# A change to a kernel

A Trainium2 kernel in raw Bass. Each change is traced through the code before it is run; then its result is given, and at the end why.

## The inputs

From the reference program:

~~~python
kernel_name = 'mk_seq_preln_d1_jaxref_r4_6215c9'
~~~

The reference program's inputs, by name, type and shape:

~~~text
L0_attn_x: float32 [8, 1024, 256]
L0_attn_in_proj_w: float32 [1024, 256]
L0_attn_conv_w: float32 [512, 512, 4]
L0_attn_conv_b: float32 [512]
L0_attn_dt_w: float32 [512, 512]
L0_attn_dt_b: float32 [512]
L0_attn_A_log: float32 [512, 16]
L0_attn_D: float32 [512]
L0_attn_B_w: float32 [16, 512]
L0_attn_C_w: float32 [16, 512]
L0_attn_out_w: float32 [256, 512]
L0_ffn_gate_w: float32 [8, 256]
L0_ffn_w_gate: float32 [8, 256, 352]
L0_ffn_w_up: float32 [8, 256, 352]
L0_ffn_w_down: float32 [8, 352, 256]
L0_ffn_sw_gate: float32 [256, 352]
L0_ffn_sw_up: float32 [256, 352]
L0_ffn_sw_down: float32 [352, 256]
L0_ffn_shared_gate_w: float32 [1, 256]
~~~

## The kernel

This version passes the check below. Parts that the changes do not touch are left out, as marked.

~~~python
from contextlib import ExitStack
import concourse.bass as bass
from concourse import mybir
F32 = mybir.dt.float32
F32R = mybir.dt.float32r
I32 = mybir.dt.int32
U32 = mybir.dt.uint32
ALU = mybir.AluOpType
ACT = mybir.ActivationFunctionType
AX = mybir.AxisListType
BATCH, SEQ, DM = 8, 1024, 256
DI, NS, TAPS = 512, 16, 4
EXPERTS, HID = 8, 352
TOK = BATCH * SEQ
P = 128
TC = 256
CHUNKS = TOK // TC
PER_SEQ = SEQ // TC
NT = TC // P
KM = DM // P
KD = DI // P
FFNS = EXPERTS + 1
HB = 3
HROWS = [P, P, HID - 2 * P]
UNITS = HB
PICKS = 2
TILE = TC
CAP = TOK + TILE
TILES = TOK * PICKS // TILE + EXPERTS
XG_ROWS = EXPERTS * CAP + TILE
OUT_ROWS = TOK + TILE
HALO = TAPS - 1
NEAR = 4
PIECES = NS // NEAR
THRING = 2 * HB
VRING = 8
RING = 4
V_BANKS = 3
MUL_LEAD, DECAY_LEAD = 5, 3
PASSES = [(0, 0), (0, 1), (1, 0)]
BY_POOL = [0, 2, 4, 6, 8, 10, 12]
ROW = DM + 4
ID_COL, W_COL = DM, DM + 1
LN_EPS, STATE_EPS, DT_MIN, CLIP = 1e-5, 1e-6, 1e-4, 5.0
CLIP_EXP = 0.006737946999085467
EVACS, PROJ_USES, POST_USES = 4, 8, 6
HEAD = 1
class Chunk:
    def __init__(self, quad, pos):
        self.quad, self.pos = quad, pos
        self.par = pos % 2
        self.pair = quad * 2 + pos // 2
        self.index = quad * 4 + pos
    def plus(self, n):
        k = self.pos + n
        return Chunk(self.quad + k // 4, k % 4)
    def fixed(self):
        return isinstance(self.index, int)
def wait(eng, sem, value):
    if not isinstance(value, int) or value > 0:
        eng.wait_ge(sem, value)
GU_SLOT, GATE_SLOT = [11, 12, 13], [12, 13, 14]
MIX_SLOT = 1
CONV_SLOT, Z_SLOT = [0, 1, 3, 4], [9, 10]
def pool_products(n):
    return sum(1 for m in BY_POOL if m < n)
def dve_products(n):
    return n - pool_products(n)
def units_of(slot, slots):
    return [u for u in range(UNITS) if slots[u] == slot]
def build(nc, x, wx, wconv, wz, wdt, wbc, wout, conv_b, dt_b, d_skip, a_log, wgate, wgu, wd, out):
    x_v = x.rearrange("(c k p) d -> c p k d", p=P, k=NT)
    out_v = out[0:TOK, :].rearrange("(c k p) d -> c p k d", p=P, k=NT)
    xg = nc.dram_tensor("x_by_expert", [XG_ROWS, ROW], F32, kind="Internal").ap()
    b_scratch = nc.dram_tensor("b_scratch", [2, 2 * NS, TC], F32, kind="Internal").ap()
    ctx = ExitStack()
    with ctx:
        def sb(name, shape, dt=F32):
            return ctx.enter_context(nc.sbuf_tensor(name, shape, dt))
        def sem(name):
            return ctx.enter_context(nc.semaphore(name))
        w_gu = sb("w_gu", [P, KM, 2 * HID])
        w_dn = sb("w_dn", [P, HB, DM])
        w_conv = [sb(f"w_conv{i}", [P, TAPS, KM, DI], F32R) for i in range(2)]
        w_z = [sb(f"w_z{i}", [P, KM, DI], F32R) for i in range(2)]
        w_dt = sb("w_dt", [P, KD, DI])
        w_bc = sb("w_bc", [P, KD, 2 * NS])
        w_out = sb("w_out", [P, KD, DM])
        w_rt = sb("w_rt", [P, KM, FFNS])
        ident = sb("ident", [P, P])
        diag_d = sb("diag_d", [P, KD, P])
        vec = sb("vec", [P, 3, KD])
        a_raw = sb("a_raw", [P, KD, NS])
        a_exp = sb("a_exp", [P, KD, NS])
        neg_a = sb("neg_a", [P, KD, NS])
        a_max = sb("a_max", [P, 2])
        a_flag = sb("a_flag", [P, 1], I32)
        upper = sb("upper", [P, P])
        ones = sb("ones", [P, P])
        zeros = sb("zeros", [P, NT, ROW])
        step_i = sb("step_i", [P, TILES], I32)
        step_f = sb("step_f", [P, TILES])
        eps_col = sb("eps_col", [P, 1])
        neg_half = sb("neg_half", [P, NT])
        iota_i = sb("iota_i", [P, EXPERTS], I32)
        half_b = sb("half_b", [P, KD])
        two_col = sb("two_col", [P, 1])
        chunk_col = sb("chunk_col", [P, 1])
        minus_one = sb("minus_one", [P, NT])
        ln_eps = sb("ln_eps", [P, NT])
        iota_f = sb("iota_f", [P, EXPERTS])
# ... lines 112 to 182 left out
        banks = [ctx.enter_context(nc.psum_tensor(f"bank{i}", [P, 512], F32)) for i in range(8)]
        tr_bank, pr_bank, o_bank, v_bank = banks[0:2], banks[2:4], banks[4], banks[5:8]
        def gu_bank(c, u, tiled):
            return v_bank[(c.par + u) % 2] if tiled else pr_bank[1] if u == 1 else o_bank
        def dn_bank(tiled):
            return v_bank[2] if tiled else pr_bank[0]
        def units_out(c, u):
            return c.index * UNITS + u + 1 + 1 + HEAD
# ... lines 191 to 268 left out
        RSTD_STEPS = 4
        NORM_STEPS = NT + NT - 1
        POST_STEPS = 1 + NT + (NT - 1) + (NT - 1) + NT + 2
        EARLY_LOADS, SMALL_LOADS = 7, 4
        def v_slot(n, h):
            return v_bank[(2 * n + h) % V_BANKS]
        def halves(c, n):
            return (c.index * NS + n) * 2
        def products(c, n):
            return c.index * len(BY_POOL) + pool_products(n), (c.index * dve_products(NS) + dve_products(n)) * 2
        def kept(c, n):
            before_c = c.quad * 3 + min(c.pos, 3)
            return before_c * len(BY_POOL) + pool_products(n), (before_c * dve_products(NS) + dve_products(n)) * 2
        def before(c, n, h):
            k = 2 * n + h
            if k >= V_BANKS:
                return c, (k - V_BANKS) // 2, (k - V_BANKS) % 2
            last = [m for m in range(2 * NS) if m % V_BANKS == k][-1]
            return c.plus(-1), last // 2, last % 2
        def hid_slot(c, u):
            return (u + c.par * UNITS) % THRING
        def run(body):
# ... lines 291 to 299 left out
            for n in range(CHUNKS - 4, CHUNKS + 1):
                c = c0.plus(n)
                body(c if n < CHUNKS else None, c.plus(-1), c.plus(1) if n + 1 < CHUNKS else None,
                     c.plus(2) if n + 2 < CHUNKS else None)
            body.before_tiles()
            for pos in range(4):
                body.tile(Chunk(0, pos), False)
            for t in range(4, TILES):
                body.tile(c0.plus(t), t == TILES - 1)
        def counted(t):
            return Chunk(t.quad + CHUNKS // 4, t.pos)
        def late_of(post):
            return None if not post or (post.fixed() and post.index == 0) else post.plus(-1)
        LAST = Chunk(0, 0).plus(CHUNKS - 1)
        class Phases:
            def before_tiles(self):
                pass
        block = ctx.enter_context(nc.Block())
        @block.sync
        def _(sp):
            def sp_wait(sem_, value):
                wait(sp, sem_, value)
                sp.sem_inc(sp_settled, 1)
            def load_x(c):
                sp_wait(pr_ready, c.plus(-2).index * PROJ_USES + 1)
                sp.dma_start(x_in[c.par][:, :, :], x_v[c.index, :, :, :]).then_inc(x_loaded[c.par], 16)
            def load_res(c):
                sp_wait(x1_stored[c.par], c.pair * 16 + 16)
                sp.dma_start(x1[c.par][:, :, :], x_v[c.index, :, :, :]).then_inc(res_loaded, 16)
            def write_b(c):
                sp_wait(b_ready, c.index + 1)
                sp_wait(b_loaded[0], c.plus(-1).index * 32)
                sp_wait(b_loaded[1], c.plus(-1).index * 32)
                for p in range(PIECES):
                    sp_wait(c_loaded[p], c.plus(-1).index * 16)
                sp.dma_start(b_scratch[c.par, :, :], b_row[:, :]).then_inc(b_written, 16)
            def load_b(c, p):
                sp_wait(b_written, c.index * 16 + 16)
                sp_wait(v_mul, c.index * NS + NEAR * (p - 1))
                src = b_scratch[c.par, NEAR * p:NEAR * (p + 1), :].rearrange("n t -> (n t)") \
                    .partition_broadcast(P)
                sp.dma_start(b_all[p % 2][:, :, :].rearrange("p n t -> p (n t)"), src) \
                  .then_inc(b_loaded[p % 2], 16)
            def load_c(c, p):
                sp_wait(b_written, c.index * 16 + 16)
                by_pool, by_dve = products(c.plus(-1), NEAR * (p + 1))
                if BY_POOL:
                    sp_wait(pool_product, by_pool)
                sp_wait(dve_product, by_dve)
                src = b_scratch[c.par, NS + NEAR * p:NS + NEAR * (p + 1), :].rearrange("n t -> (n t)") \
                    .partition_broadcast(P)
                sp.dma_start(c_all[p][:, :, :].rearrange("p n t -> p (n t)"), src).then_inc(c_loaded[p], 16)
            def store(c):
                sp_wait(mix_done, c.index + 1 + HEAD)
                sp.dma_start(out_v[c.index, :, :, :], x1[c.par][:, :, :]).then_inc(x1_stored[c.par], 16)
            class Body(Phases):
                eng = sp
                def start(self):
# ... lines 358 to 379 left out
                    for p in range(PIECES - 1):
                        load_c(Chunk(0, 0), p)
                def __call__(self, scan, post, proj, norm):
                    if norm:
                        load_x(norm)
                    if scan:
                        load_c(scan, PIECES - 1)
                        load_b(scan, 2)
                        load_b(scan, 3)
                    if late_of(post):
                        store(late_of(post))
                    if scan:
                        load_res(scan)
                    if proj:
                        write_b(proj)
                        load_b(proj, 0)
                        load_b(proj, 1)
                        for p in range(PIECES - 1):
                            load_c(proj, p)
                def before_tiles(self):
                    store(LAST)
                    sp.wait_ge(tab_ready, 1)
                    for e in range(EXPERTS):
                        row = sp.value_load(tab_zero[0:1, e:e + 1], min_val=0, max_val=XG_ROWS - TILE)
                        sp.dma_start(xg_rows(row), zeros[:, :, :]).then_inc(zero_done, 16)
                    sp.wait_ge(zero_done, 16 * EXPERTS)
                    for i in range(2):
                        sp.wait_ge(scat_done[i], CHUNKS // 2 * PICKS * NT * 16 + 16)
                    self.load_tokens(Chunk(0, 0))
                def load_tokens(self, t):
                    row = sp.value_load(tab[0:1, 1, bass.ds(t.index, 1)], min_val=0, max_val=XG_ROWS - TILE)
                    sp_wait(o_ready, POST_USES * CHUNKS + t.index - 1)
                    sp_wait(ids_ready, t.index - 1)
                    sp.dma_start(xt[t.par], xg_rows(row)).then_inc(xt_loaded[t.par], 16)
                def tile(self, t, last):
                    e = sp.value_load(tab[0:1, 0, bass.ds(t.index, 1)], min_val=0, max_val=EXPERTS)
                    sp_wait(gu_ready, (counted(t).index - 1) * UNITS)
                    sp.dma_start(t_gu[t.par], wgu[bass.ds(e, 1), :, :, :].rearrange("a p k n -> (a p) k n")) \
                      .then_inc(gu_loaded[t.par], 16)
                    if not last:
                        self.load_tokens(t.plus(1))
                    sp_wait(dn_ready, counted(t).index + HEAD)
                    sp.dma_start(t_dn[t.par], wd[bass.ds(e, 1), :, :, :].rearrange("a p k n -> (a p) k n")) \
                      .then_inc(dn_loaded[t.par], 16)
            def xg_rows(row):
                return xg[bass.ds(row, TILE), :].rearrange("(k p) d -> p k d", p=P)
# ... lines 426 to 429 left out
        def _(pe):
            mm = nc.tensor.matmul
            def transposes(bank, tiles):
                for n, tile in enumerate(tiles):
                    last = nc.tensor.transpose(bank[:, n * P:(n + 1) * P], tile, ident[:, :])
                return last
            def proj_norm(c):
                pe.wait_ge(xn_ready, c.index * NT + NT)
                wait(pe, zs_done, c.index * NT - 1)
                transposes(pr_bank[0], [x_in[c.par][:, k, b * P:(b + 1) * P] for b in range(KM) for k in range(NT)]) \
                    .then_inc(pr_ready, 1)
# ... lines 441 to 457 left out
            def proj_dt(c, half):
                pe.wait_ge(evac, c.index * EVACS + 3 + half)
                for j in range(2):
                    col = (2 * half + j) * P
                    for b in range(KD):
                        last = mm(pr_bank[half][:, j * TC:(j + 1) * TC], w_dt[:, b, col:col + P],
                                  uT[c.par][:, b, :], start=(b == 0), stop=(b == KD - 1))
                last.then_inc(pr_ready, 1)
            def proj_bc(c):
                pe.wait_ge(evac, c.index * EVACS + 3)
                for b in range(KD):
                    last = mm(pr_bank[1][0:2 * NS, 0:TC], w_bc[:, b, :], uT[c.par][:, b, :], start=(b == 0),
                              stop=(b == KD - 1))
                last.then_inc(pr_ready, 1)
            def proj_z(c, k):
                pe.wait_ge(dt_ready, c.index * NT + k + 1)
                if c.fixed() and c.index == 0:
                    pe.wait_ge(comp_done, TAPS * KM + 1)
                    pe.wait_ge(low_done, TAPS * KM + 1)
                for n, (b, (x_part, w_part)) in enumerate((b, q) for b in range(KM) for q in PASSES):
                    last = mm(pr_bank[k][:, :], xnT[x_part][:, b, HALO + k * P:HALO + (k + 1) * P],
                              w_z[w_part][:, b, :], start=(n == 0), stop=(n == KM * len(PASSES) - 1))
                last.then_inc(pr_ready, 1)
            def skip(c):
                wait(pe, y_ready, c.index * NT)
                for k in range(NT):
                    for b in range(KD):
                        mm(tr_bank[k][:, b * P:(b + 1) * P], uT[c.par][:, b, k * P:(k + 1) * P], diag_d[:, b, :],
                           start=(b == 0), stop=False, skip_group_check=True)
            def state_transpose(c, n):
                by_pool, by_dve = products(c, n + 1)
                if n in BY_POOL:
                    pe.wait_ge(pool_product, by_pool)
                else:
                    pe.wait_ge(dve_product, by_dve)
                for k in range(NT):
                    for b in range(KD):
                        last = mm(tr_bank[k][:, b * P:(b + 1) * P], v[n % VRING][:, b, k * P:(k + 1) * P], ident[:, :],
                                  is_transpose=True, start=False, stop=(n == NS - 1), skip_group_check=True)
                last.then_inc(tr_ready, 1)
            def post_y(c, h):
                pe.wait_ge(y_ready, c.index * NT + NT)
                wait(pe, o_free, c.index * POST_USES + h + HEAD)
                if h == 0:
                    pe.wait_ge(h_ready, units_out(c.plus(-1), 2))
                transposes(o_bank, [y_tok[:, k, b * P:(b + 1) * P]
                                    for b in (2 * h, 2 * h + 1) for k in range(NT)]).then_inc(o_ready, 1)
            def post_out(c):
                pe.wait_ge(o_free, c.index * POST_USES + 2 + HEAD)
                for k in range(NT):
                    for b in range(KD):
                        last = mm(o_bank[:, k * DM:(k + 1) * DM], yT[:, b, k * P:(k + 1) * P], w_out[:, b, :],
                                  start=(b == 0), stop=(b == KD - 1))
                last.then_inc(o_ready, 1)
            def post_norm(c):
                pe.wait_ge(xn2_ready, c.index * NT + NT)
                pe.wait_ge(o_free, c.index * POST_USES + 3 + HEAD)
                transposes(o_bank, [xn2[c.par][:, k, b * P:(b + 1) * P] for b in range(KM) for k in range(NT)]) \
                    .then_inc(o_ready, 1)
            def post_route(c):
                pe.wait_ge(o_free, c.index * POST_USES + 4 + HEAD)
                for k in range(NT):
                    for b in range(KM):
                        last = mm(o_bank[:, k * FFNS:(k + 1) * FFNS], xn2T[:, b, k * P:(k + 1) * P], w_rt[:, b, :],
                                  start=(b == 0), stop=(b == KM - 1))
                last = mm(o_bank[:, NT * FFNS:NT * FFNS + EXPERTS], ones[0:1, :], iota_f[0:1, :], start=True, stop=True)
                last.then_inc(o_ready, 1)
            def post_rank(c):
                pe.wait_ge(hot_ready, c.index + 1)
                pe.wait_ge(o_free, c.index * POST_USES + 5 + HEAD)
                for k in range(NT + 1):
                    place = o_bank[:, k * EXPERTS:(k + 1) * EXPERTS]
                    mm(place, ones[0:1, :], base[0:1, :], start=True, stop=False)
                    for b in range(min(k + 1, NT)):
                        for n in range(PICKS):
                            last = mm(place, (upper if b == k else ones)[:, :], hot[:, n, b, :], start=False,
                                      stop=(b == min(k, NT - 1) and n == PICKS - 1))
                last.then_inc(o_ready, 1)
            def gate_up(c, u, w, xT, tiled):
# ... lines 537 to 541 left out
                elif u == 1:
                    pe.wait_ge(zs_done, (min(c.index + 3, CHUNKS) if c.fixed() else c.index + 3) * NT)
                else:
                    pe.wait_ge(h_ready, units_out(c, 0))
                rows = HROWS[u]
# ... lines 547 to 552 left out
            def shared_down(c):
                if c.fixed() and c.index + 4 > CHUNKS:
                    pe.wait_ge(zs_done, CHUNKS * NT)
                else:
                    pe.wait_ge(xn_low, c.index + 4)
                down(c, w_dn, False)
            def down(c, w, tiled):
                pe.wait_ge(h_ready, c.index * UNITS + HB + 1 + HEAD)
                pe.wait_ge(mix_done, c.index + HEAD)
                for k in range(NT):
                    for m in range(HB):
                        rows = HROWS[m]
                        last = mm(dn_bank(tiled)[:, k * DM:(k + 1) * DM],
                                  hid[0:rows, hid_slot(c, m), k * P:(k + 1) * P], w[0:rows, m, :],
                                  start=(m == 0), stop=(m == HB - 1))
                last.then_inc(dn_ready, 1)
            def tile_transpose(t):
                pe.wait_ge(xt_loaded[t.par], t.pair * 16 + 16)
                pe.wait_ge(o_free, CHUNKS * POST_USES + t.index + HEAD)
                transposes(o_bank, [xt[t.par][:, k, b * P:(b + 1) * P] for b in range(KM) for k in range(NT)]) \
                    .then_inc(o_ready, 1)
            def project(c, slot):
                if slot in CONV_SLOT:
                    n = CONV_SLOT.index(slot)
                    proj_conv(c, n // 2, n % 2)
                if slot == 5:
                    proj_bc(c)
                if slot in (6, 7):
                    proj_dt(c, slot - 6)
                if slot in Z_SLOT:
                    proj_z(c, Z_SLOT.index(slot))
            class Body(Phases):
                eng = pe
                def start(self):
# ... lines 587 to 605 left out
                    for slot in range(NS):
                        project(Chunk(0, 0), slot)
                    proj_norm(Chunk(0, 1))
                def __call__(self, scan, post, proj, norm):
                    for slot in range(NS):
                        if slot == 0 and post:
# ... lines 612 to 615 left out
                        if post and slot in (1, 2):
                            post_y(post, slot - 1)
                        if slot == 2 and scan:
                            skip(scan)
                        if slot > 0 and slot % 2 == 0 and scan:
                            state_transpose(scan, slot - 2)
                            state_transpose(scan, slot - 1)
                        if post and slot == 3:
                            post_out(post)
# ... lines 625 to 628 left out
                        if post and slot == 10:
                            post_rank(post)
                        if proj:
                            project(proj, slot)
                        if norm and slot == 13:
                            proj_norm(norm)
                        if post:
                            for u in units_of(slot, GU_SLOT):
                                gate_up(post, u, w_gu, xn2T, False)
                def before_tiles(self):
                    shared_down(LAST)
                    tile_transpose(Chunk(0, 0))
# ... lines 641 to 653 left out
                def tile_down(self, t):
                    pe.wait_ge(dn_loaded[t.par], t.pair * 16 + 16)
                    down(counted(t), t_dn[t.par], True)
            run(Body())
        @block.scalar
        def _(act):
            af = nc.scalar.activation
            def decays(c, n):
                if n == 0:
                    act.wait_ge(dt_ready, c.index * NT + NT)
                wait(act, half_ready, halves(c, n - RING + 1))
                for b in range(KD):
                    last = af(da[n % RING][:, b, :], dt[c.par][:, b, :], ACT.Exp, scale=neg_a[:, b, n:n + 1])
                last.then_inc(da_ready, 1)
            def add_eps(c, n, h):
                act.wait_ge(v_mul, c.index * NS + n + 1)
                c_, n_, h_ = before(c, n, h)
                if n_ in BY_POOL:
                    wait(act, half_ready, halves(c_, n_) + h_ + 1)
                elif not (c.fixed() and c.index == 0 and c_ is not c):
                    if c_.pos != 3:
                        act.wait_ge(dve_kept, kept(c_, n_)[1] + h_ + 1)
                    else:
                        act.wait_ge(dve_product, products(c_, n_)[1] + h_ + 1)
                af(v_slot(n, h)[:, :], v[n % VRING][:, 2 * h:2 * h + 2, :].rearrange("p b t -> p (b t)"), ACT.Identity,
                   bias=eps_col[:, 0:1]).then_inc(v_ready, 1)
            def keep_last(c, n):
                act.wait_ge(half_ready, halves(c, n + 1))
                af(carry[:, n, :], v[n % VRING][:, :, TC - 1], ACT.Copy).then_inc(carry_done, 1)
            def normed(dst, src, scale, shift, ready):
                for k in range(NT):
                    af(dst[:, k, 0:DM], src[:, k, :], ACT.Identity, scale=scale[:, k:k + 1],
                       bias=shift[:, k:k + 1]).then_inc(ready, 1)
            def norm_apply(c):
                act.wait_ge(p_rstd_ready, (c.index + 1) * RSTD_STEPS)
                normed(x_in[c.par], x_in[c.par], p_rstd, p_shift, xn_ready)
            def take_normed(c):
                act.wait_ge(pr_ready, c.index * PROJ_USES + 1)
                wait(act, xn_low, c.index)
                for part in xnT:
                    tail = part[:, :, TC:TC + HALO] if c.pos else halo_zero[:, :, :]
                    af(part[:, :, 0:HALO], tail, ACT.Copy).then_inc(halo_done, 1)
                act.wait_ge(halo_done, c.index * 2 + 2)
                af(xnT[0][:, :, HALO:HALO + TC], pr_bank[0][:, :].rearrange("p (b t) -> p b t", b=KM), ACT.Copy) \
                    .then_inc(evac, 1)
            def project(c, slot):
                done = c.index * PROJ_USES
                if slot in (2, 5):
                    h = slot // 3
                    act.wait_ge(pr_ready, done + 2 + h)
                    for j in range(2):
                        b = 2 * h + j
                        last = af(uT[c.par][:, b, :], pr_bank[1 - h][:, j * TC:(j + 1) * TC], ACT.Identity,
                                  bias=vec[:, 0, b:b + 1])
                    last.then_inc(evac, 1)
                if slot in (7, 8):
                    h = slot - 7
                    act.wait_ge(pr_ready, done + 5 + h)
                    for j in range(2):
                        b = 2 * h + j
                        block_ = pr_bank[h][:, j * TC:(j + 1) * TC]
                        last = af(block_, block_, ACT.Tanh, scale=0.5, bias=half_b[:, b:b + 1])
                    last.then_inc(sig_ready, 1)
                if slot == 6:
                    act.wait_ge(pr_ready, done + 4)
                    wait(act, b_written, c.index * 16)
                    af(b_row[:, :], pr_bank[1][0:2 * NS, 0:TC], ACT.Copy).then_inc(evac, 1)
                    act.wait_ge(evac, (c.index + 1) * EVACS)
                    act.sem_inc(b_ready, 1)
                if slot in (10, 11):
                    k = slot - 10
                    act.wait_ge(pr_ready, done + 7 + k)
                    wait(act, y_ready, c.index * NT - NT)
                    af(zs[c.par][:, k, :], pr_bank[k][:, :], ACT.Tanh, scale=0.5).then_inc(zt_ready, 1)
            def finish(c, slot):
                if slot in (1, 2):
                    h = slot - 1
                    act.wait_ge(o_ready, c.index * POST_USES + h + 1)
                    af(yT[:, 2 * h:2 * h + 2, :], o_bank[:, :].rearrange("p (b t) -> p b t", b=2), ACT.Copy) \
                        .then_inc(o_free, 1)
                if slot == 5:
                    act.wait_ge(o_rstd_ready, (c.index + 1) * RSTD_STEPS)
                    act.wait_ge(scat_done[c.par], c.pair * PICKS * NT * 16 + 16)
                    normed(xn2[c.par], x1[c.par], o_rstd, o_shift, xn2_ready)
                if slot == 7:
                    act.wait_ge(o_ready, c.index * POST_USES + 4)
                    af(xn2T[:, :, :], o_bank[:, :].rearrange("p (b t) -> p b t", b=KM), ACT.Copy).then_inc(o_free, 1)
                if slot == 10:
                    act.wait_ge(top_ready, c.index + 1)
                    wait(act, second_done, c.index)
                    for k in range(NT):
                        af(r_exp[:, 0, k:k + 1], top[:, k, 0:1], ACT.Exp, scale=-1.0, bias=top[:, k, 1:2])
                    af(r_exp[:, 1, :], lg[:, :, EXPERTS], ACT.Exp, scale=-1.0).then_inc(r_exp_ready, 1)
                    act.wait_ge(r_exp_ready, c.index + 1)
                    af(r_den[:, :, :], r_exp[:, :, :], ACT.Identity, scale=2.0, bias=two_col[:, 0:1]) \
                        .then_inc(r_den_ready, 1)
                if slot == 11:
                    wait(act, token_done, c.index)
                    af(xn2[c.par][:, :, ID_COL].bitcast(U32), token_f[:, :], ACT.Copy).then_inc(id_ready, 1)
                    act.wait_ge(id_ready, c.index + 1)
                    af(token_f[:, :], token_f[:, :], ACT.Identity, bias=chunk_col[:, 0:1]).then_inc(token_done, 1)
                if slot == 12:
                    act.wait_ge(dest_f_ready, c.index + 1)
                    af(dest[c.par][:, :], dest_f[:, :], ACT.Copy).then_inc(dest_ready, 1)
            def gate(c, u, tiled):
                rows = HROWS[u]
                bank = gu_bank(c, u, tiled)
                act.wait_ge(gu_ready, c.index * UNITS + u + 1)
                act.wait_ge(dn_ready, c.index + HEAD)
                af(hid[0:rows, hid_slot(c, u), :], bank[0:rows, 0:TC], ACT.Tanh, scale=0.5).then_inc(th_ready, 1)
            class Body(Phases):
                eng = act
                def start(self):
                    act.wait_ge(w_small, 16 * SMALL_LOADS)
                    af(a_exp[:, :, :], a_raw[:, :, :], ACT.Exp).then_inc(a_exp_done, 1)
                    for n in range(TAPS * KM):
                        if n == TAPS:
                            norm_apply(Chunk(0, 0))
                        if n < TAPS * KM - 1:
                            act.wait_ge(comp_mm, n + 1)
                        if n == TAPS * KM - 1:
                            act.wait_ge(pool_const, 11)
                            take_normed(Chunk(0, 0))
                            act.wait_ge(comp_mm, n + 1)
                        af(w_conv[0][:, n // KM, n % KM, :], banks[n][:, :], ACT.Copy).then_inc(comp_done, 1)
                    act.wait_ge(w_early, 16 * EARLY_LOADS)
                    af(w_z[0][:, :, :], raw_z, ACT.Copy).then_inc(comp_done, 1)
                    act.wait_ge(dve_const, 3)
                    norm_apply(Chunk(0, 1))
                    for slot in range(NS):
                        project(Chunk(0, 0), slot)
                        if slot == 8:
                            decays(Chunk(0, 0), 0)
                    add_eps(Chunk(0, 0), 0, 0)
                    add_eps(Chunk(0, 0), 0, 1)
                    decays(Chunk(0, 0), 1)
                    add_eps(Chunk(0, 0), 1, 0)
                    decays(Chunk(0, 0), 2)
                    take_normed(Chunk(0, 1))
                def __call__(self, scan, post, proj, norm):
                    def ahead(n):
                        return (None, 0) if not scan else (scan, n) if n < NS else (proj, n - NS)
                    for slot in range(NS):
                        c, n = ahead(slot + DECAY_LEAD)
                        if c:
                            decays(c, n)
                        c, n = ahead(slot + 1)
                        if c:
                            add_eps(c, n, 1)
                        if post:
                            finish(post, slot)
                        if proj:
                            project(proj, slot)
                        if norm and slot == 4:
                            norm_apply(norm)
                        if post:
                            for u in units_of(slot, GATE_SLOT):
                                gate(post, u, False)
                        if norm and slot == 14:
                            take_normed(norm)
                        if scan and slot in BY_POOL and scan.pos != 3:
                            keep_last(scan, slot)
                        c, n = ahead(slot + 2)
                        if c:
                            add_eps(c, n, 0)
                def before_tiles(self):
                    self.turned(Chunk(0, 0))
                def turned(self, t):
                    act.wait_ge(o_ready, CHUNKS * POST_USES + t.index + 1)
                    af(xtT[t.par], o_bank[:, :].rearrange("p (b t) -> p b t", b=KM), ACT.Copy).then_inc(o_free, 1)
                def tile(self, t, last):
                    c = counted(t)
                    gate(c, 0, True)
                    if not last:
                        self.turned(t.plus(1))
                    gate(c, 1, True)
                    if not (t.fixed() and t.index == 0):
                        self.tile_out(t.plus(-1))
                    gate(c, 2, True)
                    if last:
                        self.tile_out(t)
                def tile_out(self, t):
                    act.wait_ge(dn_ready, counted(t).index + 2 + HEAD)
                    if not (t.fixed() and t.pair == 0):
                        act.wait_ge(sent[t.par], t.pair * NT * 16)
                    act.wait_ge(ids_ready, t.index + 1)
                    for k in range(NT):
                        last = af(yt[t.par][:, k, :], dn_bank(True)[:, k * DM:(k + 1) * DM], ACT.Copy,
                                  scale=wts[t.pos][:, k:k + 1])
                    last.then_inc(yt_ready, 1)
                    act.wait_ge(yt_ready, t.index + 1)
                    act.sem_inc(mix_done, 1)
            run(Body())
        @block.gpsimd
        def _(pool):
            def dt_times_u(c):
                if c.fixed() and c.index == 0:
                    pool.wait_ge(dtu_ready, 1)
                    return
                pool.wait_ge(dt_ready, c.index * 2 + 2)
                wait(pool, v_mul, c.index * NS)
                nc.gpsimd.tensor_tensor(out=dtu[:, :, :], in0=dt[c.par][:, :, :], in1=uT[c.par][:, :, :],
                                        op=ALU.mult).then_inc(dtu_ready, 1)
                pool.wait_ge(dtu_ready, c.index + 1)
            def c_times_state(c, n):
                pool.wait_ge(half_ready, halves(c, n + 1))
                if c.pos != 3:
                    pool.wait_ge(carry_done, kept(c, n + 1)[0])
                pool.wait_ge(c_loaded[n // NEAR], c.index * 16 + 16)
                row = c_all[n // NEAR][:, n % NEAR:n % NEAR + 1, :].to_broadcast([P, KD, TC])
                s = v[n % VRING][:, :, :]
                nc.gpsimd.tensor_tensor(out=s, in0=s, in1=row, op=ALU.mult).then_inc(pool_product, 1)
            def b_times_dtu(c, n):
                piece = n // NEAR
                if n == 0:
                    dt_times_u(c)
                if n % NEAR == 0:
                    pool.wait_ge(b_loaded[piece % 2], (c.index * 2 + piece // 2 + 1) * 16)
                wait(pool, tr_ready, c.index * NS + n - VRING + 1)
                row = b_all[piece % 2][:, n % NEAR:n % NEAR + 1, :].to_broadcast([P, KD, TC])
                nc.gpsimd.tensor_tensor(out=v[n % VRING][:, :, :], in0=dtu[:, :, :], in1=row, op=ALU.mult) \
                    .then_inc(v_mul, 1)
            def rstd(out, var, mv, shift, ready, done, c):
                pool.wait_ge(ready, c.index + 1)
                nc.gpsimd.tensor_tensor(out=var[:, :], in0=mv[:, :, 1], in1=ln_eps[:, :], op=ALU.add) \
                    .then_inc(done, 1)
                pool.wait_ge(done, c.index * RSTD_STEPS + 1)
                nc.gpsimd.tensor_tensor(out=out[:, :], in0=var[:, :], in1=neg_half[:, :], op=ALU.pow) \
                    .then_inc(done, 1)
                pool.wait_ge(done, c.index * RSTD_STEPS + 2)
                nc.gpsimd.tensor_tensor(out=shift[:, :], in0=mv[:, :, 0], in1=out[:, :], op=ALU.mult) \
                    .then_inc(done, 1)
                pool.wait_ge(done, c.index * RSTD_STEPS + 3)
                nc.gpsimd.tensor_tensor(out=shift[:, :], in0=shift[:, :], in1=minus_one[:, :], op=ALU.mult) \
                    .then_inc(done, 1)
            def second_weight(c):
                pool.wait_ge(scat_done[c.par], c.pair * PICKS * NT * 16 + 16 + NT * 16)
                w = xn2[c.par][:, :, W_COL]
                nc.gpsimd.tensor_tensor(out=w, in0=w, in1=r_exp[:, 0, :], op=ALU.mult).then_inc(second_done, 1)
            def scatter(c, n):
                if n == 0:
                    pool.wait_ge(dest_ready, c.index + 1)
                    pool.wait_ge(id_ready, c.index + 1)
                else:
                    pool.wait_ge(second_done, c.index + 1)
                pool.sem_inc(pool_settled, 1)
                for k in range(NT):
                    m = n * NT + k
                    nc.gpsimd.indirect_dma_start(
                        out=xg[:, :], out_offset=bass.IndirectOffsetOnAxis(ap=dest[c.par][:, m:m + 1], axis=0),
                        in_=xn2[c.par][:, k, :], in_offset=None).then_inc(scat_done[c.par], 16)
            class Body(Phases):
                eng = pool
                def start(self):
# ... lines 908 to 944 left out
                    for n in range(MUL_LEAD):
                        b_times_dtu(Chunk(0, 0), n)
                def __call__(self, scan, post, proj, norm):
                    for slot in range(NS):
                        if scan and slot - 1 in BY_POOL:
                            c_times_state(scan, slot - 1)
                        if post and slot == 5:
                            rstd(o_rstd, o_var, o_mv, o_shift, o_var_ready, o_rstd_ready, post)
                        if norm and slot == 3:
                            rstd(p_rstd, p_var, p_mv, p_shift, p_var_ready, p_rstd_ready, norm)
                        if post and slot == 13:
                            scatter(post, 0)
# ... lines 957 to 959 left out
                        n = slot + MUL_LEAD
                        if scan and n < NS:
                            b_times_dtu(scan, n)
                        if scan and proj and n >= NS:
                            b_times_dtu(proj, n - NS)
                def before_tiles(self):
                    for i in range(2):
                        pool.wait_ge(x1_stored[i], 16 * (CHUNKS // 2) + 16)
                    pool.wait_ge(dump_zero, 16 * NT)
                def tile(self, t, last):
                    if not (t.fixed() and t.index == 0):
                        self.send(t.plus(-1))
                    if last:
                        self.send(t)
                def send(self, t):
                    pool.wait_ge(yt_ready, t.index + 1)
                    pool.wait_ge(ids_ready, t.index + 1)
                    if not (t.fixed() and t.index == 0):
                        last = t.plus(-1)
                        pool.wait_ge(sent[last.par], (last.pair + 1) * NT * 16)
                    pool.sem_inc(pool_settled, 1)
                    for k in range(NT):
                        nc.gpsimd.indirect_dma_start(
                            out=out[:, :], out_offset=bass.IndirectOffsetOnAxis(
                                ap=ids[t.pos][:, k:k + 1], axis=0),
                            in_=yt[t.par][:, k, :], in_offset=None, compute_op=ALU.add).then_inc(sent[t.par], 16)
            run(Body())
        @block.vector
        def _(dve):
            vec_e = nc.vector
            def settle():
                dve.sem_inc(settled, 1)
            class Steps:
                def __init__(self, sem_, per, c):
                    self.sem, self.per, self.c, self.k = sem_, per, c, 0
                def did(self, ins):
                    self.k += 1
                    ins.then_inc(self.sem, 1)
                def sync(self):
                    dve.wait_ge(self.sem, self.c.index * self.per + self.k)
            def stats(c, src, st, mv, step, ready, done):
                wait(dve, done, c.index * RSTD_STEPS)
                for k in range(NT):
                    step.did(vec_e.bn_stats(st[:, k, :], src[:, k, :]))
                step.sync()
                settle()
                for k in range(NT - 1):
                    step.did(vec_e.bn_aggr(mv[:, k, :], st[:, k, :]))
                vec_e.bn_aggr(mv[:, NT - 1, :], st[:, NT - 1, :]).then_inc(ready, 1)
            def norm_stats(c):
                dve.wait_ge(x_loaded[c.par], c.pair * 16 + 16)
                wait(dve, xn_ready, c.index * NT)
                stats(c, x_in[c.par], p_st, p_mv, Steps(norm_step, NORM_STEPS, c), p_var_ready, p_rstd_ready)
            def low_normed(c):
                dve.wait_ge(evac, c.index * EVACS + 1)
                vec_e.tensor_tensor(out=xnT[1][:, :, HALO:HALO + TC],
                                    in0=pr_bank[0][:, :].rearrange("p (b t) -> p b t", b=KM),
                                    in1=xnT[0][:, :, HALO:HALO + TC], op=ALU.subtract).then_inc(xn_low, 1)
            def proj_dt(c, h):
                dve.wait_ge(sig_ready, c.index * 2 + h + 1)
                vec_e.tensor_scalar(out=dt[c.par][:, 2 * h:2 * h + 2, :],
                                    in0=pr_bank[h][:, :].rearrange("p (j t) -> p j t", j=2),
                                    scalar1=1.0, scalar2=2.0 * DT_MIN, op0=ALU.add, op1=ALU.max) \
                    .then_inc(dt_ready, 1)
            def proj_gate(c, k):
                dve.wait_ge(zt_ready, c.index * NT + k + 1)
                g = zs[c.par][:, k, :]
                vec_e.scalar_tensor_tensor(out=g, in0=g, scalar=1.0, in1=pr_bank[k][:, :], op0=ALU.add,
                                           op1=ALU.mult).then_inc(zs_done, 1)
            def scans(c, n, flag):
# ... lines 1030 to 1037 left out
                by_pool, by_dve = kept(c.plus(-1), n + 1)
                if c.pos and n in BY_POOL:
                    dve.wait_ge(carry_done, by_pool)
                if c.pos and n not in BY_POOL:
                    dve.wait_ge(dve_kept, by_dve)
                for h in range(2):
                    dve.wait_ge(v_ready, halves(c, n) + h + 1)
                    for j in range(2):
                        b = 2 * h + j
                        init = carry[:, n, b:b + 1] if c.pos else 0.0
                        p = v_slot(n, h)[:, j * TC:(j + 1) * TC]
                        s = v[n % VRING][:, b, :] if n in BY_POOL else p
                        last = vec_e.tensor_tensor_scan(s, da[n % RING][:, b, :], p, init, ALU.mult, ALU.add)
                    last.then_inc(half_ready, 1)
            def c_times_state(c, n):
                dve.wait_ge(c_loaded[n // NEAR], c.index * 16 + 16)
                row = c_all[n // NEAR][:, n % NEAR:n % NEAR + 1, :].to_broadcast([P, 2, TC])
                for h in range(2):
                    dve.wait_ge(half_ready, halves(c, n) + h + 1)
                    vec_e.tensor_tensor(out=v[n % VRING][:, 2 * h:2 * h + 2, :],
                                        in0=v_slot(n, h)[:, :].rearrange("p (j t) -> p j t", j=2), in1=row,
                                        op=ALU.mult).then_inc(dve_product, 1)
                    last = v_slot(n, h)[:, :].rearrange("p (j t) -> p j t", j=2)[:, :, TC - 1]
                    if c.pos != 3:
                        vec_e.tensor_copy(carry[:, n, 2 * h:2 * h + 2], last).then_inc(dve_kept, 1)
            def post_gate(c):
                dve.wait_ge(tr_ready, (c.index + 1) * NS)
                dve.wait_ge(zs_done, (c.index + 1) * NT)
                for k in range(NT):
                    vec_e.scalar_tensor_tensor(out=y_tok[:, k, :], in0=tr_bank[k][:, :], scalar=0.5,
                                               in1=zs[c.par][:, k, :], op0=ALU.mult, op1=ALU.mult) \
                        .then_inc(y_ready, 1)
            def finish(c, slot, step):
                if slot == 0:
                    post_gate(c)
                if slot == 4:
                    dve.wait_ge(o_ready, c.index * POST_USES + 3)
                    dve.wait_ge(res_loaded, c.index * 16 + 16)
                    r = x1[c.par][:, :, :].rearrange("p k d -> p (k d)")
                    step.did(vec_e.tensor_tensor(out=r, in0=o_bank[:, :], in1=r, op=ALU.add))
                    step.sync()
                    dve.sem_inc(o_free, 1)
                    stats(c, x1[c.par], o_st, o_mv, step, o_var_ready, o_rstd_ready)
                if slot == 9:
                    dve.wait_ge(o_ready, c.index * POST_USES + 5)
                    vec_e.tensor_copy(lg[:, :, :], o_bank[:, 0:NT * FFNS].rearrange("p (k e) -> p k e", k=NT)) \
                        .then_inc(lg_done, 1)
                    dve.wait_ge(lg_done, c.index + 1)
                    settle()
                    for k in range(NT - 1):
                        step.did(vec_e.max(top[:, k, :], lg[:, k, 0:EXPERTS]))
                    vec_e.max(top[:, NT - 1, :], lg[:, NT - 1, 0:EXPERTS]).then_inc(top_ready, 1)
                    dve.wait_ge(top_ready, c.index + 1)
                    settle()
                    for k in range(NT):
                        step.did(vec_e.max_index(top_i[:, k, :], top[:, k, :], lg[:, k, 0:EXPERTS]))
                    step.sync()
                    full = [P, PICKS, NT, EXPERTS]
                    vec_e.tensor_tensor(
                        out=hot[:, :, :, :],
                        in0=o_bank[:, NT * FFNS:NT * FFNS + EXPERTS].unsqueeze(1).unsqueeze(1).to_broadcast(full),
                        in1=top_i[:, :, 0:PICKS].rearrange("p k n -> p n k").unsqueeze(3).to_broadcast(full),
                        op=ALU.is_equal).then_inc(hot_ready, 1)
                    dve.wait_ge(hot_ready, c.index + 1)
                    dve.sem_inc(o_free, 1)
                if slot == 11:
                    dve.wait_ge(r_den_ready, c.index + 1)
                    step.did(vec_e.reciprocal(w_sh[c.par][:, :], r_den[:, 1, :]))
                    vec_e.reciprocal(xn2[c.par][:, :, W_COL], r_den[:, 0, :])
                    dve.wait_ge(o_ready, c.index * POST_USES + 6)
                    for n in range(PICKS):
                        last = vec_e.tensor_tensor(
                            out=picked[:, n, :, :],
                            in0=o_bank[:, 0:NT * EXPERTS].rearrange("p (k e) -> p k e", k=NT), in1=hot[:, n, :, :],
                            op=ALU.mult)
                    step.did(last)
                    vec_e.tensor_copy(base[:, :], o_bank[:, NT * EXPERTS:(NT + 1) * EXPERTS]).then_inc(o_free, 1)
                    step.sync()
                    vec_e.tensor_reduce(dest_f[:, :], picked[:, :, :, :].rearrange("p n k e -> p (n k) e"), AX.X,
                                        ALU.add).then_inc(dest_f_ready, 1)
                    assert step.k == POST_STEPS, step.k
            def gated(c, u, tiled):
                rows = HROWS[u]
                dve.wait_ge(th_ready, c.index * UNITS + u + 1)
                h = hid[0:rows, hid_slot(c, u), :]
                vec_e.scalar_tensor_tensor(out=h, in0=h, scalar=1.0, in1=gu_bank(c, u, tiled)[0:rows, 0:TC],
                                           op0=ALU.add, op1=ALU.mult).then_inc(hg_ready, 1)
                dve.wait_ge(hg_ready, c.index * UNITS + u + 1)
                vec_e.tensor_tensor(out=h, in0=h, in1=gu_bank(c, u, tiled)[0:rows, TC:2 * TC], op=ALU.mult) \
                    .then_inc(h_ready, 1)
            def mix(c):
                dve.wait_ge(dn_ready, c.index + 2 + HEAD)
                for k in range(NT):
                    r = x1[c.par][:, k, :]
                    last = vec_e.scalar_tensor_tensor(out=r, in0=dn_bank(False)[:, k * DM:(k + 1) * DM],
                                                      scalar=w_sh[c.par][:, k:k + 1], in1=r, op0=ALU.mult,
                                                      op1=ALU.add)
                last.then_inc(mix_done, 1)
            def tile_table():
                done = [0]
                def did(ins):
                    done[0] += 1
                    ins.then_inc(table_step, 1)
                    dve.wait_ge(table_step, done[0])
# ... lines 1142 to 1163 left out
            class Body(Phases):
                eng = dve
                def start(self):
# ... lines 1167 to 1214 left out
                    low_normed(Chunk(0, 1))
                def __call__(self, scan, post, proj, norm):
                    step = Steps(post_step, POST_STEPS, post) if post else None
                    for slot in range(NS):
                        if scan:
                            scans(scan, slot, self.flag)
                        if scan and slot not in BY_POOL:
                            c_times_state(scan, slot)
                        if post:
                            finish(post, slot, step)
                        if proj and slot in (8, 9):
                            proj_dt(proj, slot - 8)
                        if proj and slot == 11:
                            proj_gate(proj, 0)
                            proj_gate(proj, 1)
                        if norm and slot == 15:
                            low_normed(norm)
                        if norm and slot == 2:
                            norm_stats(norm)
                        if post:
                            for u in units_of(slot, GATE_SLOT):
                                gated(post, u, False)
                            if slot == MIX_SLOT and late_of(post):
                                mix(late_of(post))
                def before_tiles(self):
                    mix(LAST)
                    tile_table()
                def tile(self, t, last):
                    gated(counted(t), 0, True)
                    gated(counted(t), 1, True)
                    dve.wait_ge(xt_loaded[t.par], t.pair * 16 + 16)
                    if not (t.fixed() and t.quad == 0):
                        dve.wait_ge(sent[t.par], (t.pair - 1) * NT * 16)
                    vec_e.tensor_copy(ids[t.pos][:, :], xt[t.par][:, :, ID_COL].bitcast(U32))
                    vec_e.tensor_copy(wts[t.pos][:, :], xt[t.par][:, :, W_COL]).then_inc(ids_ready, 1)
                    gated(counted(t), 2, True)
            assert PER_SEQ == 4
            run(Body())
def kernel(**inputs):
# ... lines 1254 to 1259 left out
    def rows(a):
        return cont(a.reshape(-1, P, a.shape[1]).transpose(1, 0, 2))
    def cols(a):
        return cont(np.moveaxis(a.reshape(-1, P, *a.shape[1:]), 0, 1))
# ... lines 1264 to 1283 left out
    }
    nc = bacc.Bacc("TRN2", target_bir_lowering=False, num_devices=1)
    args = [nc.dram_tensor(f"in_{k}", a.shape, _mybir.dt.from_np(a.dtype), kind="ExternalInput").ap()
            for k, a in arrays.items()]
    out = nc.dram_tensor("out_0", (OUT_ROWS, DM), F32, kind="ExternalOutput").ap()
# ... lines 1289 to 1292 left out
~~~

## The check

Each version is built for the chip and then run in the instruction-level simulator with its race detector on. The run must end, and the outputs must be finite and agree with the reference within bounds. A version can fail by a data race, a semaphore race, a deadlock, NaN or inf, wrong values, a read of memory that it has not written, or a refusal by the build. The simulator fills memory that was never written with NaN and refuses most reads of bytes that still belong to an earlier tile.

## Change 1, to the kernel above

~~~diff
--- before.py
+++ after.py
@@ -794,28 +794,40 @@
                     def ahead(n):
                         return (None, 0) if not scan else (scan, n) if n < NS else (proj, n - NS)
                     for slot in range(NS):
-                        c, n = ahead(slot + DECAY_LEAD)
-                        if c:
-                            decays(c, n)
-                        c, n = ahead(slot + 1)
-                        if c:
-                            add_eps(c, n, 1)
-                        if post:
-                            finish(post, slot)
-                        if proj:
-                            project(proj, slot)
-                        if norm and slot == 4:
-                            norm_apply(norm)
-                        if post:
-                            for u in units_of(slot, GATE_SLOT):
-                                gate(post, u, False)
-                        if norm and slot == 14:
-                            take_normed(norm)
-                        if scan and slot in BY_POOL and scan.pos != 3:
-                            keep_last(scan, slot)
-                        c, n = ahead(slot + 2)
-                        if c:
-                            add_eps(c, n, 0)
+                        def far_decays():
+                            c, n = ahead(slot + DECAY_LEAD)
+                            if c:
+                                decays(c, n)
+                        def input_pass(n, h):
+                            c, n = ahead(n)
+                            if c:
+                                add_eps(c, n, h)
+                        def keep():
+                            if scan and scan.pos != 3:
+                                keep_last(scan, slot)
+                        def other():
+                            if proj:
+                                project(proj, slot)
+                            if post:
+                                finish(post, slot)
+                            if norm and slot == 4:
+                                norm_apply(norm)
+                            if post:
+                                for u in units_of(slot, GATE_SLOT):
+                                    gate(post, u, False)
+                            if norm and slot == 14:
+                                take_normed(norm)
+                        if slot in BY_POOL:
+                            far_decays()
+                            input_pass(slot + 1, 1)
+                            keep()
+                            input_pass(slot + 2, 0)
+                            other()
+                        else:
+                            far_decays()
+                            input_pass(slot + 1, 1)
+                            input_pass(slot + 2, 0)
+                            other()
                 def before_tiles(self):
                     self.turned(Chunk(0, 0))
                 def turned(self, t):
~~~

### Trace

1. The diff has one hunk, the ScalarE slot loop in `__call__`. Old order per slot: decays(slot+3), add_eps(slot+1,1), finish, project, norm_apply, gate, take_normed, keep_last(slot), add_eps(slot+2,0). New order: decays, add_eps(slot+1,1), keep_last, add_eps(slot+2,0), project, finish, norm_apply, gate, take_normed. It touches, among others, v_bank, v, carry, pr_bank, o_bank, uT, b_row, yT, xn2T, and the semaphores v_ready, half_ready, dve_kept, v_mul, evac, o_free, pr_ready, o_ready, b_written. No instruction, operand, shape or wait value is added or removed.

2. Counts. For each semaphore the increments keep their order. v_ready still runs (s+1,1) then (s+2,0), carry_done once per pool slot. evac comes from project and take_normed, project first in both versions. finish and project increment disjoint semaphores. The closures run in the iteration that defines them, so `slot` is current. `keep()` is called only for `slot in BY_POOL`, matching the old guard.

3. Waits of the hoisted keep and add_eps. `keep_last` waits `half_ready >= halves(c, n + 1)`, both halves of scan s. These need v_ready for (s,0) and (s,1), issued in earlier ACT slots. add_eps(n=s+2, h=0) has k = 2s+4, so `before` gives (2s+1)//2 = s, h_=1. Slot 0: waits half_ready >= halves(c,0)+2, met by scans(0). Slot 1: waits dve_kept for (1,1), from DVE `c_times_state(scan, 1)`. Slot 15: `ahead(17)` = (proj,1), k=2 < 3, last m with m%3==2 is 29, so (scan,14,1), DVE slot 14. Slot 14: (proj,0), last m is 30, so (scan,15,0).

4. Slot 14 needs a closer look. add_eps(proj,0,0) waits dve_kept for (scan,15,0), which is DVE slot 15. That needs v_ready (15,0) and (15,1) for `scans`; (15,1) is `input_pass(slot + 1, 1)` earlier in ACT slot 14. Does DVE slots 14 and 15 need ACT's other(14)? DVE slot 14 runs scans, c_times_state, then `gated(post, 2)` since GATE_SLOT = [12, 13, 14]. `gated` begins `dve.wait_ge(th_ready, c.index * UNITS + u + 1)`, with u=2. th_ready's increment for u=2 comes from ACT `gate(post, 2, False)` in other(14).

5. Verifying the bank arithmetic of step 3. `v_slot(n,h)` = v_bank[(2n+h)%3]. For (0,0) the bank is 0. In the previous chunk m=2n+h runs 0..31; m%3==0 last at 30 = (15,0). So `before(proj,0,0)` returns (c.plus(-1), 15, 0). 15 is not in BY_POOL. The wait is `act.wait_ge(dve_kept, kept(c_, n_)[1] + h_ + 1)`, or dve_product when `c_.pos == 3`. With dve_products(16)=9 and dve_products(15)=8, for scan chunk 1: kept = (1*9+8)*2 = 34, so the wait is dve_kept >= 35. DVE increments dve_kept twice per non-pool state (1,3,5,7,9,11,13,14,15): chunk 0 gives 18, chunk 1 through state 14 gives 34. The 35th is the `tensor_copy(carry...)` in c_times_state(scan,15), h=0. The value agrees.

6. Old order in slot 14: gate(post,2), take_normed(norm), then add_eps(proj,0,0) last. gate gave th_ready, DVE finished slot 14, ran slot 15's scans and c_times_state, and the wait was met. New order in slot 14 (not in BY_POOL, the else branch): `input_pass(slot + 2, 0)` precedes `other()`.

7. Following the cycle with numbers, scan = chunk 1, post = chunk 0, proj = chunk 2 (the pattern printed in `run`: post = c.plus(-1), proj = c.plus(1)). ACT stops at `wait_ge(dve_kept, 35)` in slot 14. DVE in slot 14 reaches `gated(post, 2, False)` and waits th_ready >= 0*3+2+1 = 3. ACT has issued gate for u=0 (slot 12) and u=1 (slot 13), so th_ready is 2, unless an initial value exists. `gate` has `.then_inc(th_ready, 1)` once per unit and the wait carries no HEAD term, so 3 is exactly this gate. Whatever the offset, `gated` reads the tanh that gate writes to hid, so it must follow it. DVE's wait sits in its program before slot 15; the Trainium skill, page "PSUM — Partial Sum Buffer", states ScalarE and VectorE queues are strict FIFO. The 35th dve_kept is in DVE slot 15, behind the blocked wait; gate(post,2) is behind ACT's blocked wait. Neither engine moves.

8. The first body call, scan = chunk 0. The opening lines of `run` are left out. If post is None there, no `gated` stands in DVE slot 14. add_eps(chunk 1,0,0) waits dve_kept >= (0+8)*2+1 = 17; the skip `c.fixed() and c.index == 0 and c_ is not c` does not apply. DVE slot 14 then has no dependence on other(14); `low_normed` at slot 15 comes after c_times_state(15). That call proceeds, and the cycle closes in the first call having scan, post and proj together. The printed loop over n from CHUNKS-4 = 28 has such calls (n=28: post 27, proj 29), so the cycle is reached on printed lines alone.

9. Is an earlier block met in slots 0 to 13? There add_eps(s+2,0) needs only DVE slot s scans or c_times_state, which come before finish, proj_dt and gated in that DVE slot, and follow DVE slot s-1 work fed by other(s-1), already issued. The v_mul wait, `c.index * NS + n + 1`, needs b_times_dtu(s+2), issued by Pool in slot s-3. Its tr_ready wait n-7 needs PE state_transpose(s-6), several slots back. For n=6 at slot 4: Pool slot 1, no ACT slot-4 dependence. Lines 1030 to 1037 of `scans` are left out. These slots show no cycle.

10. The swap of project before finish. Slot 2: project waits pr_ready done+2, PE slot 1's conv (proj_conv left out), issued before PE's need for finish(2)'s o_free in post_out at slot 3. Slot 7: pr_ready done+5 is proj_dt half 0 at PE slot 6. Slot 10: done+7 is proj_z(0) at PE slot 9, needing dt_ready from DVE slot 8. Slot 11: proj_z(1) at PE slot 10 follows post_rank, which waits hot_ready and o_free from DVE slot 9, not from ACT finish(11). Slot 5: done+3 is the conv at PE slot 4. None closes a cycle on the printed lines.

11. Races from reordering. Waits that earlier ACT instructions supplied by position: hoisted add_eps carries its own v_mul and bank waits, and keep_last its half_ready wait. carry[:, n] was last read by scans(n) itself, covered by that wait. project now runs without finish's same-slot waits, but behind the add_eps wait on DVE slot s, which is later in DVE's stream. finish after project has only more waits before it. No unordered access appears before slot 14.

12. Weighing. The build sees the same instructions. No race was found ahead of slot 14. The cycle ACT add_eps(proj,0,0) → DVE c_times_state(scan,15) → DVE gated(post,2) → ACT gate(post,2) holds on every schedule, from the first call with scan, post and proj present. The forecast is a deadlock.

Verdict before the run: it deadlocks (chance of passing: 2 in 100).

### Result

The version deadlocked.

~~~text
DeadlockException: Deadlock detected!
simulate(): machine quiescent with 24 timeline(s) still parked — deadlock:
  core 0 I-20423: parked on SemWait { wait: SyncWait { sync_type: semaphore, id: 126, ant_name: Some("dve_kept"), wait_mode: sem_ge_imm, wait_value: Some(35), wait_reg: None }, receive_overhead_ns: 8 }
  core 0 I-244: parked on SemWait { wait: SyncWait { sync_type: semaphore, id: 125, ant_name: Some("dve_product"), wait_mode: sem_ge_imm, wait_value: Some(36), wait_reg: None }, receive_overhead_ns: 0 }
  core 0 I-29478: parked on SemWait { wait: SyncWait { sync_type: semaphore, id: 145, ant_name: Some("half_ready"), wait_mode: sem_ge_imm, wait_value: Some(66), wait_reg: None }, receive_overhead_ns: 8 }
  core 0 I-33873: parked on SemWait { wait: SyncWait { sync_type: semaphore, id: 184, ant_name: Some("th_ready"), wait_mode: sem_ge_imm, wait_value: Some(3), wait_reg: None }, receive_overhead_ns: 7 }
  core 0 I-6286: parked on SemWait { wait: SyncWait { sync_type: semaphore, id: 125, ant_name: Some("dve_product"), wait_mode: sem_ge_imm, wait_value: Some(36), wait_reg: None }, receive_overhead_ns: 29 }
[cut]
~~~

## Trying a fix

Step 7 found this fault: the parked `dve_kept` 35 is ScalarE's `add_eps(proj, 0, 0)` in slot 14, and `th_ready` 3 is VectorE's `gated(post, 2, False)`. In that slot alone, `other()` must precede `input_pass(slot + 2, 0)`; the visible message is cut.

~~~diff
--- before.py
+++ after.py
@@ -827,6 +827,9 @@
                             far_decays()
                             input_pass(slot + 1, 1)
+                            if slot == NS - 2:
+                                other()
                             input_pass(slot + 2, 0)
-                            other()
+                            if slot != NS - 2:
+                                other()
                 def before_tiles(self):
                     self.turned(Chunk(0, 0))
~~~

In slot 14 the gate for unit 2 raises `th_ready` to 3 before the pass waits for VectorE's slot 15, so the cycle opens. That slot regains the original order; all other slots keep the hoist. The passes there wait for scans, products or carry copies that VectorE issues before that slot's gating. No count or space changes. The remaining risk is a cycle or race hidden until now, involving left-out lines or the swap of `project` and `finish`. Chance of passing: 90 in 100.

The patched version passed the check.

The pass confirms that the cycle is gone and that the hoist in the other slots and the swap of `project` and `finish` held in this check; neither was tested alone, and the patched version was not run on a chip. The patch cures the fault and gives up the early pass in slot 14. "`other()` must precede" is too wide: the cycle needs only `gate(post, 2, False)` first, so by the printed lines `take_normed(norm)` could follow the pass (not run).

## Why change 1 failed

The rule: an engine goes past no wait in its program until that wait is met, so an instruction that feeds another engine cannot stand behind a wait on what that engine does only after it has waited for that instruction. The Trainium skill, "PSUM — Partial Sum Buffer", states that both queues are strict FIFO. Before the change, `gate` came before `add_eps(c, n, 0)`, last in the slot. A chip would hang too (not run).

The trace in hindsight. Steps 4 to 7 decided it. Step 8 rested on left-out lines of `run` for `post` being None in the first call; the stop at 35 rather than 17 settles that this call got through.

Step 9 rested on left-out lines of `scans`, and step 10 on the left-out `proj_conv`. The patched version keeps the hoist outside slot 14 and the swap of `project` and `finish`, and its pass bears both steps out. It also ran past slot 14 with the race detector on, which agrees with step 11 for the order that it keeps; the order of slot 14 as first changed was not run beyond the block.

To carry over. When a waiting instruction is moved earlier in an engine's slot, evaluate its wait at every slot, those where the ring index wraps into the next chunk included, and check whether the producer's engine must first pass a wait fed, directly or through other engines, by an instruction that now comes after the moved one.
